# A change to a kernel

A Trainium2 kernel in raw Bass. Each change is traced through the code before it is run; then its result is given, and at the end why.

## The inputs

From the reference program:

~~~python
kernel_name = 'mk_decoder_postln_d1_seqx_r8_cc8c5e'
~~~

The reference program's inputs, by name, type and shape:

~~~text
x: float32 [32, 64, 256]
ctx_2048: float32 [32, 64, 256]
L0_attn_w_project: float32 [768, 256]
L0_attn_w_out: float32 [256, 256]
L0_xattn_Wq: float32 [64, 64]
L0_xattn_bq: float32 [64]
L0_xattn_Wk: float32 [64, 64]
L0_xattn_bk: float32 [64]
L0_xattn_Wv: float32 [64, 64]
L0_xattn_bv: float32 [64]
L0_xattn_Wo: float32 [64, 64]
L0_xattn_bo: float32 [64]
L0_ffn_w1: float32 [1024, 256]
L0_ffn_b1: float32 [1024]
L0_ffn_ln_g: float32 [1024]
L0_ffn_ln_b: float32 [1024]
L0_ffn_w2: float32 [256, 1024]
L0_ffn_b2: float32 [256]
~~~

## The kernel

This version passes the check below. Parts that the changes do not touch are left out, as marked.

~~~python
import itertools
from contextlib import ExitStack
import numpy as np
import concourse.bass as bass
from concourse import mybir
ALU = mybir.AluOpType
ACT = mybir.ActivationFunctionType
AXL = mybir.AxisListType
F32 = mybir.dt.float32
BF16 = mybir.dt.bfloat16
F16 = mybir.dt.float16
P = 128
D = 256
NPAIR = 16
SEQ = 64
SH, SD = 16, 16
XH, XC = 8, 8
# ... lines 18 to 23 left out
HALF, HH = 64, XH // 2
ROW_M = 6 * XC
K_MAX, K_EXP = ROW_M, ROW_M + 2
XW = ("qA", "qB", "kA", "kB", "v", "o")
XBIAS = ("qA", "qB", "kA", "kB", "v", "o")
ROTATED = XBIAS[0:4]
AHEAD = 14
LEAD = 1
class Pair:
    def __init__(self, turn, off):
        self.turn, self.off = turn, off
        self.v = 2 * turn + off
        self.p = off % 2
        self.uses = turn + off // 2
        self.ring, self.rounds = off % 3, off // 3
        self.slot, self.laps = off % 4, off // 4
    def plus(self, n):
        return Pair(self.turn, self.off + n)
class Event:
    def __init__(self, sem, steps):
        self.sem, self.steps = sem, steps
    def at(self, pair, step):
        return self.steps * pair.v + step
def build_layer(nc, x, xT, ctx, wpT, woT, xW, xB, rows, w1T, w2T, attn_tables, rotary_tables, out):
    with ExitStack() as outer:
        es = outer
        def sb(name, shape, dt=F32):
            return es.enter_context(nc.sbuf_tensor(name, shape, dt))
        def bank(name, dt=F32):
# ... lines 53 to 55 left out
        def event(name, steps=1):
            return Event(sem(name), steps)
# ... lines 58 to 60 left out
        ident, mask = att_tab[:, 0:P], att_tab[:, P:P + SEQ]
# ... lines 62 to 76 left out
        XALL = sb("XALL", [P, NPAIR, D])
        ones = sb("ones", [P, P])
        wsum, wtot = sb("wsum", [P, 2, 4]), sb("wtot", [P, 2])
        wmean, winv = sb("wmean", [P, 2]), sb("winv", [P, 2])
        amax, sumsq, rms = sb("amax", [P, NPAIR]), sb("sumsq", [P, NPAIR]), sb("rms", [P, NPAIR])
        ceil1, inv1 = sb("ceil1", [P, NPAIR]), sb("inv1", [P, NPAIR])
        mul1, deq1 = sb("mul1", [P, NPAIR]), sb("deq1", [P, NPAIR])
        halves = sb("halves", [P, NPAIR])
        rnd, rnd16, nrnd16 = sb("rnd", [P, 1]), sb("rnd16", [P, 1]), sb("nrnd16", [P, 1])
        identh = sb("identh", [P, P], F16)
        US = sb("US", [P, 2, D])
        RD = sb("RD", [P, 16])
        AN = sb("AN", [P, 2, 2, SEQ])
        AT = sb("AT", [P, D])
        Y2, st2, mv2, rs2 = sb("Y2", [P, D]), sb("st2", [P, 6]), sb("mv2", [P, 2]), sb("rs2", [P, 3])
        sqs = sb("sqs", [P, D])
        g_b = [bank(f"g_b{n}") for n in range(2)]
        ln1 = event("ln1", 7)
        u_sb, ut_ps, u_nrm = event("u_sb", 2), event("ut_ps", 2), event("u_nrm", 4)
        at_ps, at_sb, xo_ps = event("at_ps"), event("at_sb"), event("xo_ps")
        ln2 = event("ln2", 7)
        s_amax, s_sq = sem("s_amax"), sem("s_sq")
        s_st, s_pow = sem("s_st"), sem("s_pow")
        GROUPS = (slice(0, NPAIR - 2), slice(NPAIR - 2, NPAIR - 1), slice(NPAIR - 1, NPAIR))
        phase_a = outer.enter_context(ExitStack())
        es = phase_a
        X = sb("X", [P, 2, D])
        XT = sb("XT", [P, 2, 2, P])
        C = sb("C", [P, 4, D])
# ... lines 106 to 113 left out
        AO = sb("AO", [P, 2, P])
# ... lines 115 to 118 left out
        QA = sb("QA", [P, 6, HH, D], BF16)
        KA = sb("KA", [P, 6, HH, D], BF16)
        VA = sb("VA", [P, 2, 2, 2, XH, 32])
        MX = sb("MX", [P, 2, 2, HH, 2])
        MR = sb("MR", [64, P], BF16)
        PB = sb("PB", [P, 4, 2, D])
        mx_b = [bank(f"mx_b{n}") for n in range(2)]
        e_b = [bank(f"e_b{n}") for n in range(2)]
        u_b = bank("u_b")
# ... lines 128 to 131 left out
        s_ones, s_late = sem("s_ones"), sem("s_late")
# ... lines 133 to 136 left out
        qk_ps, qk_sb, km = event("qk_ps"), event("qk_sb"), [event(f"km{c}") for c in range(2)]
        vs_ps, vs_sb = event("vs_ps"), event("vs_sb", 3)
        crossed = sem("crossed")
        sc_ps, sc_sub = event("sc_ps"), event("sc_sub", 4)
        s_exp, s_sum, s_norm = event("s_exp", 2), event("s_sum", 2), event("s_norm")
        pt_ps, pt_sb = event("pt_ps", 2), event("pt_sb", 2)
        ao_ps, ao_sb, op_ps = event("ao_ps"), event("ao_sb"), event("op_ps")
        ro_ps = {n: event(n + "_ps") for n in "qk"}
        ro_sb = {n: event(n + "_rot", 2) for n in "qk"}
        split = {n: event(n + "_split", 5) for n in "qk"}
        xv_ps, xv_sb = event("xv_ps"), event("xv_sb")
# ... lines 148 to 151 left out
        mx_ps, mx_red = event("mx_ps", 16), event("mx_red", 16)
        mt_ps, mt_sb = event("mt_ps", 2), event("mt_sb", 4)
        e_ps, e_sb, pv = event("e_ps", 16), event("e_sb", 16), event("pv", 8)
        s_wabs, s_wtot, s_wq = sem("s_wabs"), sem("s_wtot"), sem("s_wq")
        s_wround, s_wclip = sem("s_wround"), sem("s_wclip")
        WEIGHTS = [((w1f, w1q, k // 4, k % 4), (w2f, w2q, k // 4, k % 4))[k // 4] for k in range(8)]
        W_SUM, W_TOTAL, W_ROUND = 2, 6, 7
# ... lines 159 to 161 left out
        def wait(eng, ev, pair, step):
            eng.wait_ge(ev.sem, ev.at(pair, step))
        def carry_wait():
            nc.vector.tensor_copy(unused[:], half[:])
        def real(pair):
            return 0 <= pair.v < NPAIR
        def fresh(pair):
            return real(pair) and pair.v > 2
        def has(pair, back):
            return not isinstance(pair.v, int) or pair.v >= back
        def tile_at(i, n):
            return i.plus(n // 16), n % 16
# ... lines 174 to 182 stand in the diff
            for u in range(2):
                last = nc.tensor.transpose(ps[:, P * u:P * u + P], AN[:, u].rearrange("p b c -> p (b c)"), ident)
            last.then_inc(at_ps.sem, 1)
        def x_out_proj(pe, i, ps):
            wait(pe, at_sb, i, 1)
            nc.tensor.matmul(ps[:, 0:D], xw["o"], AT[:, :], start=True, stop=True).then_inc(xo_ps.sem, 1)
        def at_copy(act, i, g):
            wait(act, at_ps, i, 1)
            if has(i, 1):
                wait(act, xo_ps, i.plus(-1), 1)
            nc.scalar.activation(AT[:, :], g_b[g][:, 0:D], ACT.Identity, bias=xb["v"]).then_inc(at_sb.sem, 1)
        def square_sum(act, i):
            wait(act, ln2, i, 7)
            if has(i, 1):
                act.wait_ge(s_sq, i.v)
            nc.scalar.activation(sqs[:].unsqueeze(1), XALL[:, bass.ds(i.v, 1), :], ACT.Square,
# ... lines 199 to 205 stand in the diff
                wait(dve, u_nrm, i.plus(-1), 4)
                wait(dve, at_ps, i.plus(-1), 1)
            nc.vector.reciprocal(RD[:].rearrange("p (u h) -> p u h", u=2).unsqueeze(3),
                                 sums[:, :, :, XC:XC + 1]).then_inc(u_nrm.sem, 1)
            wait(dve, u_nrm, i, 2 * b + 1)
            nc.vector.tensor_tensor(AN[:, :, b, :].rearrange("p u (h c) -> p u h c", c=XC), sums[:, :, :, 0:XC],
                                    RD[:].rearrange("p (u h) -> p u h", u=2).unsqueeze(3).broadcast_to([P, 2, XH, XC]),
                                    ALU.mult).then_inc(u_nrm.sem, 1)
        def norm2_stats(dve, i, g):
            wait(dve, xo_ps, i, 1)
            if has(i, 1):
                wait(dve, ln2, i.plus(-1), 7)
            wait(dve, ln1, i, 7)
            nc.vector.scalar_tensor_tensor(out=Y2[:].unsqueeze(1), in0=g_b[g][:, 0:D].unsqueeze(1), scalar=xb["o"],
                                           in1=XALL[:, bass.ds(i.v, 1), :], op0=ALU.add, op1=ALU.add).then_inc(ln2.sem, 1)
# ... lines 221 to 231 left out
        def rstd(pool, ev, i, mv, rs):
# ... lines 233 to 237 left out
            nc.gpsimd.tensor_scalar(rs[:, 2:3], mv[:, 0:1], rs[:, 1:2], -1.0, ALU.mult, ALU.mult).then_inc(ev.sem, 1)
        def mean_square(dve, n):
            c = GROUPS[n]
            dve.wait_ge(s_sq, c.stop)
            nc.vector.tensor_scalar(sumsq[:, c], sumsq[:, c], 1.0 / D, EPS, ALU.mult, ALU.add).then_inc(s_pow, 1)
# ... lines 243 to 246 left out
        def factors(dve, n):
            def link(ins, step):
                ins.then_inc(s_st, 1)
                dve.wait_ge(s_st, 5 * n + step)
            c = GROUPS[n]
            dve.wait_ge(s_pow, 2 * n + 2)
            link(nc.vector.tensor_tensor(ceil1[:, c], amax[:, c], rms[:, c], ALU.mult), 1)
            link(nc.vector.tensor_scalar(ceil1[:, c], ceil1[:, c], 1e-5, None, ALU.max), 2)
            link(nc.vector.reciprocal(inv1[:, c], ceil1[:, c]), 3)
            link(nc.vector.scalar_tensor_tensor(out=mul1[:, c], in0=inv1[:, c], scalar=127.0, in1=rms[:, c],
                                                op0=ALU.mult, op1=ALU.mult), 4)
            link(nc.vector.tensor_scalar(deq1[:, c], ceil1[:, c], wmean[:, 0:1], 1.0 / 127.0, ALU.mult, ALU.mult), 5)
        def bodies(eng, body):
            for k in range(-LEAD, NPAIR):
                body(Pair(0, k))
        @block.sync
        def _(sp):
# ... lines 264 to 277 left out
            def store_parts(n, j):
                if has(j, 2):
                    sp.wait_ge(expand[n][j.plus(-2).ring], NEXPAND * (j.plus(-2).rounds + 1))
                wait(sp, split[n], j, 5)
# ... lines 282 to 284 left out
            def expand_rows(n, j):
                if has(j, 3):
                    wait(sp, e_ps, j.plus(-3), 16)
                elif n == "k":
# ... lines 289 to 291 left out
                for e in range(2):
                    src = parts_hbm[n][j.p].rearrange("t (e c w) x -> e c t (w x)", e=2, c=XC)[e]
                    first = src[:, 0:1].broadcast_to([XC, 3, 2 * HH * D]) if n == "q" else src[:, 0:3]
                    for g, group in enumerate((first, src[:, 1:4])):
                        low = HALF * e + 3 * XC * g
                        sp.dma_start(dst[low:low + 3 * XC, 2 * j.ring:2 * j.ring + 2].rearrange("p b h x -> p (b h x)"),
# ... lines 298 to 311 left out
            p0, p1, p2, p3 = (Pair(0, a) for a in range(4))
# ... lines 313 to 326 left out
            def prologue():
# ... lines 328 to 336 left out
                sp.dma_start(row_tab[:], rows.rearrange("(a n) -> a n", a=1).broadcast_to([P, SEQ + D + 3 * INNER])).then_inc(ld_ffn, 16)
# ... lines 338 to 367 left out
        def _(pe):
            last_read = {}
            def use(bank, ev, pair, step):
                if bank.name in last_read:
                    pe.wait_ge(*last_read[bank.name])
                last_read[bank.name] = (ev.sem, ev.at(pair, step))
                return bank
            def qk_proj(a, bank):
                pe.wait_ge(ld_xT[a.p], 16 * (a.uses + 1))
                ps = use(bank, qk_sb, a, 1)
                for c in range(4):
                    for k in range(2):
                        last = nc.tensor.matmul(ps[:, P * c:P * c + P], wp[:, k, P * c:P * c + P],
                                                XT[:, a.p, k, :], start=k == 0, stop=k == 1)
                last.then_inc(qk_ps.sem, 1)
            def v_proj(a, bank):
                pe.wait_ge(ld_xT[a.p], 16 * (a.uses + 1))
                ps = use(bank, vs_sb, a, 3)
                for k in range(2):
                    last = nc.tensor.matmul(ps[:, 0:D], XT[:, a.p, k, :], wp[:, k, 2 * D:3 * D], start=k == 0, stop=k == 1)
                last.then_inc(vs_ps.sem, 1)
            def scores(a):
                banks = [use(g_b[r], sc_sub, a, 4 - r) for r in range(2)]
# ... lines 391 to 394 left out
                for c in range(2):
                    wait(pe, km[c], a, 1)
                    for r in range(2):
                        for b in range(2):
                            last = nc.tensor.matmul(g_b[r][SEQ * b:SEQ * b + SEQ, D * c:D * c + D],
# ... lines 400 to 402 left out
                last.then_inc(sc_ps.sem, 1)
            def transpose_p(a):
                wait(pe, s_norm, a, 1)
                for g in range(2):
                    ps = use(g_b[2 - g], pt_sb, a, g + 1)
                    for j in range(4):
                        h = 2 * (4 * g + j)
                        last = nc.tensor.transpose(ps[:, P * j:P * j + P],
                                                   SP[:, h:h + 2, :].rearrange("p h s -> p (h s)"), ident)
                    last.then_inc(pt_ps.sem, 1)
            def self_pv(a):
                ps = use(g_b[2], ao_sb, a, 1)
# ... lines 415 to 417 left out
                for j in range(8):
                    for b in range(2):
                        col = P * (j // 4) + SEQ * b
                        last = nc.tensor.matmul(ps[32 * (j % 4):32 * (j % 4) + 32, col:col + SEQ],
                                                VM[:, b, 32 * j:32 * j + 32], PT[:, j, SEQ * b:SEQ * b + SEQ],
                                                start=True, stop=True)
                last.then_inc(ao_ps.sem, 1)
            def out_proj(a):
                ps = use(g_b[1], ln1, a, 1)
                wait(pe, ao_sb, a, 1)
                for c in range(2):
                    last = nc.tensor.matmul(ps[:, 0:D], AO[:, c, :], wout[:, c, :], start=c == 0, stop=c == 1)
                last.then_inc(op_ps.sem, 1)
            def rotary_proj(n, bank, j):
# ... lines 432 to 438 left out
                ps = use(bank, ro_sb[n], j, 2)
                nc.tensor.matmul(ps[:, 0:D], xw[n + "A"], src, start=True, stop=True)
                nc.tensor.matmul(ps[:, D:2 * D], xw[n + "B"], src, start=True, stop=True).then_inc(ro_ps[n].sem, 1)
            def xv_proj(v):
                pe.wait_ge(ld_c[v.slot], 16 * (v.laps + 1))
                ps = use(g_b[1], xv_sb, v, 1)
                for s in range(2):
                    last = nc.tensor.matmul(ps[:, P * s:P * s + P], C[:, v.slot, P * s:P * s + P], xw["v"],
                                            start=True, stop=True)
                last.then_inc(xv_ps.sem, 1)
# ... lines 449 to 466 left out
            def max_transpose(i, b, g):
                ps = use(g_b[g], mt_sb, i, 2 * b + 2)
                wait(pe, mx_red, i, 8 * b + 8)
                nc.tensor.matmul(ps[0:16, 0:P], MX[:, b].rearrange("p e h u -> p (e h u)"), ident,
# ... lines 471 to 477 left out
            def exp_head(i, n, k):
                b, s4, sc, low = n // 8, (n // 4) % 2, (n // 2) % 2, HALF * (n % 2)
                h = 2 * s4 + k
                m = nc.tensor.matmul(e_b[n % 2][:, D * k:D * k + D],
                                     KA[low:low + K_EXP, 2 * i.ring + b, h, P * sc:P * sc + P],
                                     QA[low:low + K_EXP, 2 * i.ring + b, h, :], start=True, stop=True)
                if k == 1:
                    m.then_inc(e_ps.sem, 1)
            def pv_quad(i, m):
# ... lines 487 to 501 stand in the diff
                return 16 * v + 2 * m + 2 + late
            def weight_total(g):
                use(g_b[g], Event(s_wq, 0), Pair(0, 0), 1)
                pe.wait_ge(s_wabs, 8)
# ... lines 506 to 508 left out
            def body(i):
                prev, nxt, j, a = i.plus(-1), i.plus(1), i.plus(2), i.plus(3)
                for s in range(16):
# ... lines 512 to 523 left out
                        pv_quad(prev, 7)
                    if s == 1 and fresh(a):
                        qk_proj(a, g_b[2])
                    if s == 2 and real(i):
                        max_transpose(i, 1, 0)
                    if s == (2 if i.v >= 0 else 5) and real(j):
                        rotary_proj("q", g_b[1], j)
                    if s == 3 and real(prev):
                        u_transpose(pe, prev, 1, use(g_b[2], u_nrm, prev, 4))
                    if s == 4 and fresh(a):
                        scores(a)
                    if s == 5 and real(prev):
                        att_transpose(pe, prev, use(g_b[2], at_sb, prev, 1))
                    if s == 7 and real(nxt):
                        xv_proj(nxt)
                    if s == 9 and fresh(a):
                        rotary_proj("k", g_b[2], a)
                    if s == 9 and real(prev):
                        x_out_proj(pe, prev, use(g_b[1], ln2, prev, 1))
                    if s == 10 and real(nxt):
                        max_transpose(nxt, 0, 0)
                    if s == 12 and real(i.plus(4)):
                        v_proj(i.plus(4), g_b[0])
                    if s == 12 and real(a):
                        transpose_p(a)
                    if s == 13 and real(i):
                        u_transpose(pe, i, 0, use(g_b[1], u_nrm, i, 2))
                    if s == 13 and real(a):
                        self_pv(a)
                    if s == 13 and i.v == W_TOTAL:
                        weight_total(2)
                    if s == 15 and real(a):
                        out_proj(a)
                    for m in range(7):
                        if real(i) and pv_step(i.v, m) == 16 * i.v + s:
                            pv_quad(i, m)
            def prologue():
                p0, p1, p2 = (Pair(0, n) for n in range(3))
# ... lines 562 to 585 left out
            pv_quad(Pair(0, NPAIR - 1), 7)
        @block.scalar
        def _(act):
            def qk_copy(a, bank):
# ... lines 590 to 594 left out
                nc.scalar.activation(QK[:].rearrange("p c t -> p (c t)"), bank[:, :], ACT.Copy).then_inc(qk_sb.sem, 1)
            def v_copy(a, bank):
# ... lines 597 to 600 left out
                nc.scalar.activation(VS[:], bank[:, 0:D], ACT.Copy).then_inc(vs_sb.sem, 1)
                for b in range(2):
                    rows = slice(SEQ * b, SEQ * b + SEQ)
                    nc.scalar.activation(VM[rows, b].rearrange("p (j e f) -> p j e f", e=2, f=SD)[:, :, b],
                                         bank[rows, 0:D].rearrange("p (j e f) -> p j e f", e=2, f=SD)[:, :, b],
                                         ACT.Copy).then_inc(vs_sb.sem, 1)
# ... lines 607 to 610 left out
            def pt_copy(a):
                for g in range(2):
# ... lines 613 to 615 left out
                    nc.scalar.activation(PT[:, 4 * g:4 * g + 4, :].rearrange("p j t -> p (j t)"),
                                         g_b[2 - g][:, :], ACT.Copy).then_inc(pt_sb.sem, 1)
            def ao_copy(a):
# ... lines 619 to 621 left out
                nc.scalar.activation(AO[:].rearrange("p c t -> p (c t)"), g_b[2][:, 0:D], ACT.Copy).then_inc(ao_sb.sem, 1)
            def mt_copy(i, b, g):
# ... lines 624 to 626 left out
                    act.wait_ge(mrow[before.ring][1 - b], NMROW * (before.rounds + 1))
                nc.scalar.activation(MR[0:16, :], g_b[g][0:16, 0:P], ACT.Copy, scale=-1.0).then_inc(mt_sb.sem, 1)
            def exp_tile(i, n):
                wait(act, e_ps, i, n + 1)
                if has(i, 1) or n >= 4:
                    act.wait_ge(pv.sem, 8 * i.v + n // 2 - 1)
                nc.scalar.activation(PB[:, n % 4].rearrange("p e t -> p (e t)"), e_b[n % 2][:, :], ACT.Exp,
# ... lines 634 to 644 stand in the diff
            def xv_copy(v):
# ... lines 646 to 652 stand in the diff
            def weight_sum(n):
                w, q, k, c = WEIGHTS[n]
                act.wait_ge(ld_ffn, 48)
                nc.scalar.activation(q[:].rearrange("p k n -> p (k n)")[:, 512 * c:512 * c + 512], w[:, 512 * c:512 * c + 512],
                                     ACT.Abs, accum_out=wsum[:, k, c:c + 1]).then_inc(s_wabs, 1)
# ... lines 658 to 667 left out
            def prologue():
                p0, p1, p2 = (Pair(0, n) for n in range(3))
# ... lines 670 to 685 left out
                self_exp(p2, 0)
            def body(i):
                prev, nxt, j, a = i.plus(-1), i.plus(1), i.plus(2), i.plus(3)
                for s in range(16):
                    if real(i):
                        exp_tile(i, s)
                    if s == int(i.v == NPAIR - 1) and real(prev):
                        u_copy(prev, 1)
                    if s == 0 and real(j):
                        norm1(j)
                    if s == 0 and fresh(a):
                        qk_copy(a, g_b[2])
                    if s == 1 and real(i):
                        mt_copy(i, 1, 0)
                    if s == 5 and real(prev):
                        at_copy(act, prev, 2)
                    if s == 7 and real(nxt):
                        xv_copy(nxt)
                    if s == 7 and fresh(a):
                        self_exp(a, 1)
                        self_exp(a, 0)
                    if s == 8 + int(i.v >= NPAIR - 2) and real(i):
                        u_copy(i, 0)
                    if s == 9 and real(nxt):
                        mt_copy(nxt, 0, 0)
                    if s == 12 and real(a):
                        pt_copy(a)
                    if s == 13 and real(prev):
                        norm2(act, prev)
                    if s == 13 and real(a):
# ... lines 716 to 719 left out
                        square_sum(act, prev)
                    if s in (3, 11) and W_SUM <= i.v < W_SUM + 4:
                        weight_sum(2 * (i.v - W_SUM) + s // 8)
                    if s in (3, 11) and W_ROUND <= i.v < W_ROUND + 4:
                        weight_round(2 * (i.v - W_ROUND) + s // 8)
            prologue()
            bodies(act, body)
            u_copy(Pair(0, NPAIR - 1), 1)
        def k_mask(eng, ops, a, c, ev):
            wait(eng, qk_sb, a, 1)
            if has(a, 1):
                wait(eng, sc_ps, a.plus(-1), 1)
            ops.tensor_tensor(KM[:, c], QK[:, 2 + c, :].unsqueeze(1).broadcast_to([P, 4, P]),
                      kmask.unsqueeze(2).broadcast_to([P, 4, P]), ALU.mult).then_inc(ev[c].sem, 1)
        def ones_rows(ops, r):
# ... lines 735 to 737 left out
        def self_norm(eng, ops, a):
            wait(eng, s_sum, a, 2)
            ops.tensor_tensor(SP[:], SP[:], srec[:].unsqueeze(2).broadcast_to([P, SH, SEQ]),
                              ALU.mult).then_inc(s_norm.sem, 1)
        def split_parts(eng, ops, n, j):
            ev = split[n]
# ... lines 744 to 757 left out
        def _(dve):
# ... lines 759 to 764 left out
            def minus_max(a, r):
# ... lines 766 to 768 left out
                nc.vector.tensor_tensor(SP[:].rearrange("p (c r k) s -> p c r k s", c=2, r=2)[:, :, r],
                                        g_b[r][:, :].rearrange("p (c k s) -> p c k s", c=2, s=SEQ),
                                        smax[:].rearrange("p (c r k) -> p c r k", c=2, r=2)[:, :, r].unsqueeze(3)
                                        .broadcast_to([P, 2, 4, SEQ]), ALU.subtract).then_inc(sc_sub.sem, 1)
            def self_sum(a):
# ... lines 774 to 778 left out
                nc.vector.reciprocal(srec[:], ssum[:]).then_inc(s_sum.sem, 1)
# ... lines 780 to 789 left out
            def rotate(n, bank, j):
                wait(dve, ro_ps[n], j, 1)
                if has(j, 1):
                    wait(dve, split[n], j.plus(-1), 2)
                for m, tab in ((0, cos), (1, sin)):
                    nc.vector.scalar_tensor_tensor(out=rot[n][:, m, :], in0=bank[:, D * m:D * m + D],
                                                   scalar=xb[n + "AB"[m]], in1=tab[:],
                                                   op0=ALU.add, op1=ALU.mult).then_inc(ro_sb[n].sem, 1)
# ... lines 798 to 805 left out
            def mt_low(i, b, g):
                wait(dve, mt_sb, i, 2 * b + 1)
                nc.vector.scalar_tensor_tensor(out=MR[32:48, :], in0=g_b[g][0:16, 0:P], scalar=-1.0, in1=MR[0:16, :],
                                               op0=ALU.mult, op1=ALU.subtract).then_inc(mt_sb.sem, 1)
            def weight_clip(n, step):
                w, q, k, c = WEIGHTS[n]
                cols = slice(512 * c, 512 * c + 512)
                if step == 0:
# ... lines 814 to 820 stand in the diff
                dve.wait_ge(s_wtot, 1)
                nc.vector.tensor_reduce(wtot[:], g_b[2][:, 0:8].rearrange("p (k c) -> p k c", k=2), AXL.X, ALU.add).then_inc(s_wq, 1)
                dve.wait_ge(s_wq, 1)
                nc.vector.tensor_scalar(wmean[:], wtot[:], 1.0 / (D * INNER), 1e-5, ALU.mult, ALU.max).then_inc(s_wq, 1)
                dve.wait_ge(s_wq, 2)
                nc.vector.reciprocal(winv[:], wmean[:]).then_inc(s_wq, 1)
            dve.wait_ge(ld_att, 16)
            for r in range(2):
                own = slice(HALF * r, HALF * r + HALF)
                nc.vector.tensor_copy(identb[own, :].rearrange("p (b t) -> p b t", b=2),
                                      ident[own, own].unsqueeze(1).broadcast_to([HALF, 2, HALF])).then_inc(s_tab, 1)
            nc.vector.tensor_copy(maskb[:], mask.unsqueeze(1).broadcast_to([P, 8, SEQ])).then_inc(s_tab, 1)
            def body(i):
                prev, nxt, j, a = i.plus(-1), i.plus(1), i.plus(2), i.plus(3)
                for s in range(16):
                    ahead, n = tile_at(i, s + AHEAD)
                    if real(ahead):
                        max_tile(ahead, n)
                    if s == 2 and real(i):
                        mt_low(i, 1, 0)
                    if s == (2 if i.v >= 0 else 5) and real(j):
                        rotate("q", g_b[1], j)
                    if s == 3 and real(prev):
                        u_norm(dve, prev, 1, 2)
                    if s == 4 and fresh(a):
                        row_max(a, 1)
                        row_max(a, 0)
                        minus_max(a, 1)
                    if s == 7 and fresh(a):
                        minus_max(a, 0)
                    if s == 9 and real(a):
                        self_sum(a)
                    if s == 9 and real(a) and not fresh(a):
                        rotate("k", e_b[1], a)
                    if s == 10 and real(nxt):
                        mt_low(nxt, 0, 0)
                    if s == 10 and fresh(a):
                        rotate("k", g_b[2], a)
                    if s == 10 and real(prev):
                        norm2_stats(dve, prev, 1)
                    if s == 13 and real(i):
                        u_norm(dve, i, 0, 1)
                    if s == 14 and real(prev):
                        norm2_max(dve, prev)
                    if s == 15 and real(a):
                        norm1_stats(a)
                    if s == 14 and i.v == W_TOTAL:
                        weight_scale()
                    if s == 4 and i.v == NPAIR - 1:
# ... lines 870 to 877 stand in the diff
                row_max(p0, 1)
                row_max(p0, 0)
                minus_max(p0, 1)
                minus_max(p0, 0)
# ... lines 882 to 884 left out
                nc.vector.tensor_copy(identh[:], ident).then_inc(s_tab, 1)
# ... lines 886 to 900 left out
            prologue()
            bodies(dve, body)
        @block.gpsimd
        def _(pool):
# ... lines 905 to 914 stand in the diff
            pool.wait_ge(s_pad[0], 2)
            pool.wait_ge(ld_att, 16)
            def prologue():
                p0, p1, p2 = (Pair(0, n) for n in range(3))
# ... lines 919 to 930 left out
            def body(i):
# ... lines 932 to 941 left out
                if i.v == NPAIR - 1:
# ... lines 943 to 952 left out
        H = sb("H", [P, NPAIR, INNER])
# ... lines 954 to 960 left out
        sc = sb("sc", [P, NPAIR, 8])
# ... lines 962 to 964 left out
        qb, qt_ps, qt_sb = event("qb"), event("qt_ps"), event("qt_sb")
        f_ps, f_sb, silu, xb2 = event("f_ps"), event("f_sb"), event("silu"), event("xb2")
        gelu, hn, shift = event("gelu"), event("hn", 3), event("shift")
        zs, zg, yn, ymax, sqr = event("zs"), event("zg"), event("yn"), event("ymax"), event("sqr")
        s_base, s_root, fac = sem("s_base"), sem("s_root"), event("fac", 4)
        qd, q2_ps, q2_sb, z_ps = event("qd"), event("q2_ps"), event("q2_sb"), event("z_ps")
        zn, zshift, on = event("zn", 3), event("zshift"), event("on")
# ... lines 972 to 981 left out
        last = Pair(0, NPAIR - 1)
        TURNS1, TURNS2 = NPAIR + 3, NPAIR + 9
        def low_half(words):
            return words.bitcast(F16).rearrange("p (n two) -> p n two", two=2)[:, :, 0]
        def pair_at(t, lag):
            return Pair(0, t - lag) if 0 <= t - lag < NPAIR else None
# ... lines 988 to 990 left out
        DRAIN = NPAIR + LAG_G + 1
        ROOTS = list(itertools.accumulate(1 if t < DRAIN else 2 for t in range(TURNS2)))
        @block.scalar
        def _(act):
# ... lines 995 to 1004 left out
            def second_values(t):
# ... lines 1006 to 1013 left out
                if j:
# ... lines 1015 to 1017 left out
                    nc.scalar.activation(Q2[:, j.p, :], H[:, j.v, :], ACT.Identity, bias=rnd16[:],
                                         scale=sc[:, j.v, 6:7]).then_inc(qd.sem, 1)
                if i := pair_at(t, 4):
# ... lines 1021 to 1023 left out
                    nc.scalar.activation(SQ[:], H[:, i.v, :], ACT.Square, accum_out=sc[:, i.v, 0:1]).then_inc(sqr.sem, 1)
# ... lines 1025 to 1030 left out
            for t in range(TURNS1):
                first_values(t)
                if t == 1:
                    at_copy(act, last, 0)
                if t == 5:
                    norm2(act, last)
                    square_sum(act, last)
# ... lines 1038 to 1040 left out
        def _(pool):
            def turn(t):
                if i := pair_at(t, 4):
                    wait(pool, yn, i, 1)
                if (i := pair_at(t, 3)) and i.v != NPAIR - 1:
                    wait(pool, zs, i, 1)
                    nc.gpsimd.tensor_tensor(H[:, i.v, :], H[:, i.v, :], gam, ALU.mult).then_inc(zg.sem, 1)
                if z := pair_at(t, 8):
# ... lines 1049 to 1051 left out
                    nc.gpsimd.tensor_scalar(O[:, z.p, :], Z[:, z.ring, :], root[:, (z.v + LAG_Z) % 4, 2:3], nmz[:, z.p, 0:1],
                                            ALU.mult, ALU.add).then_inc(on.sem, 1)
# ... lines 1054 to 1061 left out
                elif BASES[t] > (BASES[t - 1] if t else 0):
# ... lines 1063 to 1067 left out
            rstd(pool, ln2, last, mv2, rs2)
            mean_power(pool, 2)
            for n in range(NPAIR):
                wait(pool, qb, Pair(0, n), 1)
# ... lines 1072 to 1075 left out
        def _(pe):
# ... lines 1077 to 1093 left out
            def second_product(j):
# ... lines 1095 to 1099 left out
                m.then_inc(q2_ps.sem, 1)
                wait(pe, q2_sb, j, 1)
                if has(j, 2):
                    wait(pe, zn, j.plus(-2), 1)
                for k in range(8):
                    m = nc.tensor.matmul(z_b[j.p][:, 0:D], Q2T[:, j.p, k, :], w2q[:, k, :], start=k == 0, stop=k == 7)
                m.then_inc(z_ps.sem, 1)
            pe.wait_ge(s_tab, 4)
            u_transpose(pe, last, 1, g_b[1])
            for t in range(TURNS1):
                if t == 2:
                    att_transpose(pe, last, g_b[0])
                if t == 3:
                    x_out_proj(pe, last, g_b[1])
                first_product(t)
            for n in range(NPAIR):
                second_product(Pair(0, n))
        @block.vector
        def _(dve):
            def quantise(i):
                if has(i, 2):
                    wait(dve, qt_ps, i.plus(-2), 1)
                nc.vector.tensor_scalar(QB[:, i.p, :], XALL[:, i.v, :], mul1[:, i.v:i.v + 1], ROUND16,
                                        ALU.mult, ALU.add).then_inc(qb.sem, 1)
            def first_bias(i):
# ... lines 1125 to 1127 left out
                nc.vector.scalar_tensor_tensor(out=YB[:, i.p, :], in0=f_b[i.p][:], scalar=deq1[:, i.v:i.v + 1],
                                               in1=b1r, op0=ALU.mult, op1=ALU.add).then_inc(f_sb.sem, 1)
            def row_added(j):
                if j.v == NPAIR - 1:
                    wait(dve, zs, j, 1)
                    nc.vector.tensor_tensor(H[:, j.v, :], H[:, j.v, :], gam, ALU.mult).then_inc(zg.sem, 1)
                wait(dve, zg, j, 1)
                nc.vector.tensor_tensor(H[:, j.v, :], H[:, j.v, :], bet, ALU.add).then_inc(yn.sem, 1)
            def row_ceiling(f, prev):
                nc.vector.tensor_scalar(sc[:, f.v, 4:5], sc[:, f.v, 1:2], prev[:, 1:2], 1e-5,
                                        ALU.mult, ALU.max).then_inc(fac.sem, 1)
            def row_inverse(f):
                wait(dve, fac, f, 1)
                nc.vector.reciprocal(sc[:, f.v, 5:6], sc[:, f.v, 4:5]).then_inc(fac.sem, 1)
            def row_factors(f, prev):
                wait(dve, fac, f, 2)
                nc.vector.tensor_scalar(sc[:, f.v, 6:7], sc[:, f.v, 5:6], prev[:, 1:2], 127.0,
                                        ALU.mult, ALU.mult).then_inc(fac.sem, 1)
                nc.vector.tensor_scalar(sc[:, f.v, 7:8], sc[:, f.v, 4:5], wmean[:, 1:2], 1.0 / 127.0,
                                        ALU.mult, ALU.mult).then_inc(fac.sem, 1)
            def shift_h(g, prev):
                if has(g, 2):
                    wait(dve, zs, g.plus(-2), 1)
                nc.vector.tensor_scalar(nmh[:, g.p, 0:1], mvh[:, g.p, 0:1], prev[:, 0:1], -1.0,
                                        ALU.mult, ALU.mult).then_inc(shift.sem, 1)
            def shift_z(o, prev):
                if has(o, 2):
                    wait(dve, on, o.plus(-2), 1)
                nc.vector.tensor_scalar(nmz[:, o.p, 0:1], mvz[:, o.p, 0:1], prev[:, 2:3], -1.0,
                                        ALU.mult, ALU.mult).then_inc(zshift.sem, 1)
            def base_n(s, t):
                wait(dve, sqr, s, 1)
                nc.vector.tensor_scalar(base[:, t % 2, 1:2], sc[:, s.v, 0:1], 1.0 / INNER, EPS,
                                        ALU.mult, ALU.add).then_inc(s_base, 1)
            def row_max_abs(j):
                wait(dve, yn, j, 1)
                nc.vector.tensor_reduce(sc[:, j.v, 1:2], H[:, j.v, :], AXL.X, ALU.max,
                                        apply_absolute_value=True).then_inc(ymax.sem, 1)
            def z_sum(z):
# ... lines 1167 to 1170 left out
                nc.vector.scalar_tensor_tensor(out=Z[:, z.ring, :], in0=z_b[z.p][:, 0:D], scalar=sc[:, z.v, 7:8],
                                               in1=XALL[:, z.v, :], op0=ALU.mult, op1=ALU.add).then_inc(zn.sem, 1)
# ... lines 1173 to 1235 left out
                    z_sum(z)
                    z_stats(z)
                    z_base(z, t)
            nc.vector.memset(base[:], 1.0).then_inc(s_base, 1)
            mean_square(dve, 1)
            for t in range(TURNS1):
                if t == 1:
                    u_norm(dve, last, 1, 1)
                if t == 4:
                    norm2_stats(dve, last, 1)
                    factors(dve, 1)
                if t == 7:
                    norm2_max(dve, last)
                    mean_square(dve, 2)
                if i := pair_at(t, 0):
# ... lines 1251 to 1258 left out
        def _(sp):
            for n in range(NPAIR):
                j = Pair(0, n)
                wait(sp, on, j, 1)
                sp.dma_start(out[j.v], O[:, j.p, :]).then_inc(st_o[j.p], 16)
            for p in range(2):
                sp.wait_ge(st_o[p], 16 * (NPAIR // 2))
def kernel(x, ctx_2048, L0_attn_w_project, L0_attn_w_out, L0_xattn_Wq, L0_xattn_bq, L0_xattn_Wk, L0_xattn_bk,
# ... lines 1267 to 1270 left out
    def flat(a):
        return np.ascontiguousarray(np.asarray(a))
    x = np.asarray(x)
    def by_parity(c):
        return c.reshape(HH, 2, XC).transpose(1, 2, 0).reshape(-1)
    chan = np.arange(XH * XC).reshape(XH, XC)
    plain = by_parity(chan)
    swap = by_parity(chan.reshape(XH, 2, XC // 2)[:, ::-1].reshape(XH, XC))
    inv_freq = (np.float32(1.0) / np.float32(10000.0) ** (np.arange(0, XC, 2, dtype=np.float32) / np.float32(XC)))
    angle = np.arange(D, dtype=np.float32)[:, None] * inv_freq[None, :].astype(np.float32)
    angle = np.concatenate([angle, angle], axis=-1).T
    sign = np.where(np.arange(XC) < XC // 2, -1.0, 1.0).astype(np.float32)[:, None]
    cos = np.tile(np.repeat(np.cos(angle), 2 * HH, axis=0), (2, 1))
    sin = np.tile(np.repeat(np.sin(angle) * sign, 2 * HH, axis=0), (2, 1))
    mask = np.where(np.arange(SEQ)[None, :] > (np.arange(P) % SEQ)[:, None], MASK, 0.0)
    kmask = (np.arange(P)[:, None] % HALF) // SD == np.arange(4)[None, :]
    weights = {"qA": np.asarray(L0_xattn_Wq)[plain], "qB": np.asarray(L0_xattn_Wq)[swap],
               "kA": np.asarray(L0_xattn_Wk)[plain], "kB": np.asarray(L0_xattn_Wk)[swap],
               "v": np.asarray(L0_xattn_Wv), "o": np.asarray(L0_xattn_Wo)}
    biases = {"qA": np.asarray(L0_xattn_bq)[plain], "qB": np.asarray(L0_xattn_bq)[swap],
# ... lines 1291 to 1303 stand in the diff
        "ctx": flat(ctx_2048).reshape(NPAIR, P, D),
        "wpT": flat(np.asarray(L0_attn_w_project).T), "woT": flat(np.asarray(L0_attn_w_out).T),
        "xW": cross_w, "xB": cross_b,
        "rows": flat(np.concatenate([np.asarray(v) for v in (L0_xattn_bv, L0_ffn_b2, L0_ffn_ln_g, L0_ffn_ln_b, L0_ffn_b1)])),
        "w1T": flat(np.asarray(L0_ffn_w1).T), "w2T": flat(np.asarray(L0_ffn_w2).T),
        "attn_tables": np.concatenate([np.eye(P), mask, kmask], axis=1).astype(np.float32),
        "rotary_tables": np.stack([cos, sin], axis=1).astype(np.float32),
# ... lines 1311 to 1314 left out
    aps["out"] = nc.dram_tensor("out_y", (NPAIR, P, D), F32, kind="ExternalOutput").ap()
    build_layer(nc, **aps)
    result = run_bass_kernel_spmd(nc, [{"in_" + n: a for n, a in arrays.items()}], core_ids=[0])
    return result.results[0]["out_y"].reshape(x.shape)
~~~

## The check

Each version is built for the chip and then run in the instruction-level simulator with its race detector on. The run must end, and the outputs must be finite and agree with the reference within bounds. A version can fail by a data race, a semaphore race, a deadlock, NaN or inf, wrong values, a read of memory that it has not written, or a refusal by the build. The simulator fills memory that was never written with NaN and refuses most reads of bytes that still belong to an earlier tile.

## Change 1, to the kernel above

~~~diff
--- before.py
+++ after.py
@@ -174,9 +174,7 @@
         def u_transpose(pe, i, b, ps):
             wait(pe, u_sb, i, b + 1)
             for u in range(2):
-                for s4 in range(2):
-                    q = 2 * u + s4
-                    last = nc.tensor.transpose(ps[:, P * q:P * q + P], US[:, s4, P * u:P * u + P], ident)
+                last = nc.tensor.transpose(ps[:, P * u:P * u + P], US[:, b, P * u:P * u + P], ident)
             last.then_inc(ut_ps.sem, 1)
         def att_transpose(pe, i, ps):
             wait(pe, u_nrm, i, 4)
@@ -199,7 +197,7 @@
                                  accum_out=sumsq[:, bass.ds(i.v, 1)]).then_inc(s_sq, 1)
         def u_norm(dve, i, b, g):
             wait(dve, ut_ps, i, b + 1)
-            sums = g_b[g][:, :].rearrange("p (u h c) -> p u h c", u=2, c=32)
+            sums = g_b[g][:, 0:D].rearrange("p (u h c) -> p u h c", u=2, c=16)
             if b == 1:
                 wait(dve, u_nrm, i, 2)
             elif has(i, 1):
@@ -487,15 +485,15 @@
                 b, s4, sc = m // 4, (m // 2) % 2, m % 2
                 if m % 4 == 0:
                     wait(pe, xv_sb, i, 1)
-                    if b == 1:
-                        wait(pe, u_sb, i, 1)
-                    elif has(i, 1):
-                        wait(pe, u_sb, i.plus(-1), 2)
+                    if has(i, 1):
+                        wait(pe, u_sb, i.plus(-1), b + 1)
                 wait(pe, e_sb, i, 2 * m + 2)
                 for j in range(4):
-                    last = nc.tensor.matmul(u_b[32 * j:32 * j + 32, D * s4:D * s4 + D],
-                                            VA[:, i.p, sc, b, 4 * s4 + j, :], PB[:, (2 * m + j % 2) % 4, j // 2, :],
-                                            start=sc == 0, stop=sc == 1)
+                    own = 32 * (4 * s4 + j) - 16 * s4
+                    last = nc.tensor.matmul(u_b[32 * j:32 * j + 32, D * b:D * b + D],
+                                            VA[:, i.p, sc, b].rearrange("p h c -> p (h c)")[:, own:own + 32],
+                                            PB[:, (2 * m + j % 2) % 4, j // 2, :],
+                                            start=s4 == 0 and sc == 0, stop=s4 == 1 and sc == 1)
                 last.then_inc(pv.sem, 1)
             def pv_step(v, m):
                 late = int(v >= NPAIR - 2)
@@ -634,11 +632,9 @@
                                      scale=XC ** -0.5).then_inc(e_sb.sem, 1)
             def u_copy(i, b):
                 wait(act, pv, i, 4 * b + 4)
-                if b == 1:
-                    wait(act, ut_ps, i, 1)
-                elif has(i, 1):
-                    wait(act, ut_ps, i.plus(-1), 2)
-                nc.scalar.activation(US[:].rearrange("p s t -> p (s t)"), u_b[:, :], ACT.Copy).then_inc(u_sb.sem, 1)
+                if has(i, 1):
+                    wait(act, ut_ps, i.plus(-1), b + 1)
+                nc.scalar.activation(US[:, b, :], u_b[:, D * b:D * b + D], ACT.Copy).then_inc(u_sb.sem, 1)
             def norm1(a):
                 wait(act, ln1, a, 6)
                 nc.scalar.activation(XALL[:, a.v, :], Y1[:], ACT.Identity, bias=rs1[:, 2:3], scale=rs1[:, 1:2]).then_inc(ln1.sem, 1)
@@ -646,7 +642,7 @@
                 wait(act, xv_ps, v, 1)
                 if has(v, 2):
                     wait(act, pv, v.plus(-2), 8)
-                act.wait_ge(s_ones, 1)
+                act.wait_ge(s_ones, 2)
                 nc.scalar.activation(VA[:, v.p].rearrange("p s b h c -> p (s b) h c")[:, :, :, 0:XC],
                                      g_b[1][:, 0:D].rearrange("p (q h c) -> p q h c", q=4, h=XH),
                                      ACT.Copy).then_inc(xv_sb.sem, 1)
@@ -814,7 +810,7 @@
                     dve.wait_ge(s_wround, n + 1)
                     nc.vector.tensor_scalar(w[:, cols], w[:, cols], ROUND, 1.0, ALU.subtract, ALU.min).then_inc(s_wclip, 1)
                 else:
-                    dve.wait_ge(s_wclip, 2 * n + 1)
+                    dve.wait_ge(s_wclip, 4 * (n // 2) + n % 2 + 1)
                     nc.vector.tensor_scalar(q[:].rearrange("p k n -> p (k n)")[:, cols], w[:, cols],
                                             -1.0, None, ALU.max).then_inc(s_wclip, 1)
             def weight_scale():
@@ -870,8 +866,10 @@
                         mean_square(dve, 0)
                     if s == 11 and i.v == NPAIR - 1:
                         factors(dve, 0)
-                    if s in (6, 8, 13, 14) and W_ROUND <= i.v < W_ROUND + 4:
-                        weight_clip(2 * (i.v - W_ROUND) + s // 12, s in (8, 14))
+                    if s == 1 and W_ROUND <= i.v - 1 < W_ROUND + 4:
+                        for step in range(2):
+                            for piece in range(2):
+                                weight_clip(2 * (i.v - 1 - W_ROUND) + piece, step)
             def prologue():
                 p0, p1, p2 = (Pair(0, n) for n in range(3))
                 k_mask(dve, nc.vector, p0, 0, km)
@@ -905,10 +903,11 @@
             for t, v in ((epsc, EPS), (half, -0.5)):
                 nc.gpsimd.memset(t[:], v).then_inc(s_init, 1)
             nc.gpsimd.memset(VM[:], 0.0).then_inc(s_init, 1)
-            nc.gpsimd.memset(VA[:], 1.0).then_inc(s_ones, 1)
+            for half_cols, v in ((0, 1.0), (1, 0.0)):
+                nc.gpsimd.memset(VA[:].rearrange("p a s b h (z c) -> p (a s b h) z c", z=2)[:, :, half_cols], v).then_inc(s_ones, 1)
             for t, v in ((ones, 1.0), (halves, -0.5), (rnd, ROUND), (rnd16, ROUND16), (nrnd16, -OFF16)):
                 nc.gpsimd.memset(t[:], v).then_inc(s_late, 1)
-            pool.wait_ge(s_ones, 1)
+            pool.wait_ge(s_ones, 2)
             pool.wait_ge(s_late, NLATE)
             pool.wait_ge(s_init, NINIT)
             ones_rows(nc.gpsimd, 0)
@@ -1291,13 +1290,14 @@
               "kA": np.asarray(L0_xattn_bk)[plain], "kB": np.asarray(L0_xattn_bk)[swap],
               "v": np.asarray(L0_xattn_bv), "o": np.asarray(L0_xattn_bo)}
     split = np.arange(2 * XC * 2 * HH).reshape(2 * XC, 2, HH).transpose(1, 0, 2).reshape(2, 64)
+    packed = np.arange(64).reshape(2, HH, XC).transpose(1, 0, 2).reshape(-1)
     cross_w, cross_b = np.zeros((P, len(XW), P), np.float32), np.zeros((P, len(XBIAS)), np.float32)
     for b in range(2):
         own = np.arange(64 * b, 64 * b + 64)
         for k, n in enumerate(XW):
-            cross_w[64 * b:64 * b + 64, k, split[b] if n in ROTATED else own] = weights[n].T
+            cross_w[64 * b:64 * b + 64, k, split[b] if n in ROTATED else own] = weights[n].T[packed] if n == "o" else weights[n].T
         for k, n in enumerate(XBIAS):
-            cross_b[split[b] if n in ROTATED else own, k] = biases[n]
+            cross_b[split[b] if n in ROTATED else own, k] = biases[n][packed] if n == "v" else biases[n]
     arrays = {
         "x": flat(x).reshape(NPAIR, P, D),
         "xT": flat(x.reshape(NPAIR, P, 2, P).transpose(0, 3, 2, 1)),
~~~

### Trace

1. The hunks in order.
- `u_transpose`: two transposes of `US[:, b, ...]` into `ps[:, 0:256]`, in place of four.
- `u_norm`: `sums` views `g_b[g][:, 0:D]` with c=16.
- `pv_quad`: the `u_sb` waits change; the output is `u_b[32j:32j+32, D*b:D*b+D]`; the stationary operand is a 32-column window of `VA` at `own`; one accumulation group spans four quads.
- `u_copy`: the `ut_ps` waits change; half of `u_b` is copied into `US[:, b, :]`.
- `xv_copy`: waits `s_ones >= 2`.
- `weight_clip`: step 1 waits `s_wclip >= 4*(n//2) + n%2 + 1`.
- DVE body: four clips at s == 1, one body later.
- Pool: two memsets of `VA`, each incrementing `s_ones`; Pool waits for 2.
- Host: `packed` permutes the rows of the "o" weight and the "v" bias.

2. Contents of `VA`. Each head has 32 columns. The view `(z c)` with z=2 gives 16 columns per half, so columns 0:16 become 1.0 and 16:32 become 0.0. The two memsets write disjoint bytes and together cover all of `VA`. `xv_copy` then overwrites columns 0:8. A head reads as 8 values, 8 ones, 16 zeros. `s_ones` ends at 2, and both printed waits now ask for 2, so `xv_copy` follows both memsets. Pool writes SBUF only, which is legal.

3. The windows. For s4=0, `own = 32*j`: head j, data first, zeros last. For s4=1, `own = 32*(4+j) - 16`. At j=0 this is 112:144, the zeros of head 3 followed by the data of head 4. At j=3 it is 208:240, inside 256. Output partitions 32j..32j+15 therefore receive head j and 32j+16..32j+31 receive head 4+j, each adding zeros to the other's rows. The moving operand `PB[:, (2m + j%2)%4, j//2, :]` is unchanged.

4. Accumulation flags. Can a `start` clear an open group? The Trainium skill, page "PSUM — Partial Sum Buffer", states that a first matmul clears the written-bits of the whole bank on the quadrants it writes and leaves the data. Quads m=0..3 form the group of b=0 with `start` at m=0; m=4..7 form the group of b=1 with `start` at m=4. Each j owns one quadrant. The b=0 group is complete at m=3 before m=4 clears its bits, and b=1 is complete at `pv_quad(prev, 7)` before the next m=0, as matmuls complete in program order. The sums survive.

5. Layout after the transpose. `US[:, b, P*u:P*u+P]` is 128 by 128; transposed, column 16*h' + c holds packed head h' = 2j + s4. `sums` has shape [P, 2, 8, 16]; column 8 is a ones column, so the denominator at `XC:XC+1` is right. In `AN` the packed index is 16j + 8*s4 + c, and the original channel is 32*s4 + 8j + c. `packed` reshapes to [s4, j, c] and transposes to [j, s4, c], which yields exactly that channel: index 8 maps to 32, index 16 to 8. The "o" rows and the "v" bias follow the same map, so the values agree.

6. `US` reuse. `u_copy(i, b)` writes `US[:, b]`, last read by `u_transpose(i-1, b)`, which raises `ut_ps` to 2(i-1)+b+1. The new wait asks for that count. The reader waits `u_sb` at 2i+b+1. Both directions are ordered.

7. `u_b`, same bytes. `pv_quad(i, 4b)` overwrites half b, last read by `u_copy(i-1, b)`; the wait `u_sb >= 2(i-1)+b+1` covers that read. `u_copy(i, b)` waits `pv >= 8i+4b+4`, the end of its own group. By address the halves are ordered.

8. `u_b`, same bank. `u_b` is one bank: columns 0:512 fp32 are 2 KiB per partition. Both halves lie in it, and both the copy and each quad touch all four quadrants. The Trainium skill, page "PSUM — Partial Sum Buffer", states that two engines on one bank and quadrant collide even at disjoint columns, and that guarding must go by bank. The removed lines did that: m=4 waited `u_sb(i, 1)`, m=0 waited `u_sb(i-1, 2)`. Does another wait order `u_copy(i, 0)` against `pv_quad(i, 4)`?

9. Pair 0 by hand. `u_copy(0, 0)` is issued at s=8, after `exp_tile(0, 8)`, and waits `pv >= 4`. `pv_step(0, 4)` is 10. `pv_quad(0, 4)` waits `xv_sb >= 1`, raised one body earlier, skips the `u_sb` wait since `has(0, 1)` is false, and waits `e_sb >= 10`. That count is raised by `exp_tile(0, 9)`, issued on ScalarE after the copy. The Trainium skill, page "PSUM — Partial Sum Buffer", gives the ScalarE queue as strict FIFO, so the copy is dispatched before that exp. It does not state that the later increment proves the copy complete, and no wait on `u_sb >= 1` stands between them on either engine in the printed lines. The order rests on issue order alone.

10. Middle pair, b=1. `u_copy(7, 1)` sits at s=0 of body 8, after `exp_tile(8, 0)`. `pv_quad(8, 0)` at step 2 waits `u_sb >= 15`, the copy (7, 0), and `e_sb >= 130`, from `exp_tile(8, 1)`. The count 16 is not awaited. Again only issue order separates the read from the write.

11. Late pairs. For i.v = 14, `8 + int(i.v >= NPAIR - 2)` puts `u_copy(14, 0)` at s=9, after `exp_tile(14, 9)`. `pv_quad(14, 4)` waits `e_sb >= 16*14 + 10 = 234`, which `exp_tile(14, 9)` raises before the copy starts, and `u_sb >= 28`, the copy (13, 1). The copy waits `pv >= 116`, met once quad 3 ends. Both are then free together: TensorE writes columns 256:512 while ScalarE reads 0:256 of the same bank. Here not even issue order helps. The same holds for `u_copy(15, 0)` at s=9 of body 15 against `pv_quad(15, 4)`, which waits `e_sb >= 250` and `u_sb >= 30`. A `u_sb` wait inside lines 512 to 523 is not printed and is not assumed. This is a bank conflict that nothing orders.

12. Weight clips. In body W_ROUND+1 the order is (0, step 0), (1, step 0), (0, step 1), (1, step 1), raising `s_wclip` to 1, 2, 3, 4. Step 1 waits 1 for n=0, 2 for n=1, 5 for n=2, 30 is not reached: n=7 waits 4*3+1+1 = 14, and its step 0 is increment 14. The total stays 16. `s_wround` for pieces n, n+1 is raised at s=3 and s=11 of the previous body, so no cycle forms. The last clips fall in body 11, inside the loop. `weight_round` is left out.

13. Deadlock. The new `u_sb` and `ut_ps` waits ask for counts lower than before, so they add no cycle.

14. Weighing. Values, flags, semaphore counts and `US` close. The bank conflict on `u_b` stays open: weakly from pair 0 onward, and without any order at pairs 14 and 15. The forecast is a data race, reported as a PSUM bank conflict between `u_copy` and `pv_quad`.

Verdict before the run: it fails with a data race (chance of passing: 20 in 100).

### Result

The version failed with a data race.

~~~text
PsumBankConflict: PSUM bank conflict (core 0): PE WRITE(u_b) and the earlier Activation READ(u_b) both use PSUM bank 6, partitions 0-31, and nothing orders them: the earlier instruction is Activation instruction #528 and engine PE is only synchronized with Activation instructions through #527.
Prior Instruction I-5996 : ACT Activation wait:S[ut_ps]>=27 out=[dt.float32@US_set:[[512, 128], [1, 256]]] in=[dt.float32@u_b_set:[[512, 128], [1, 256]], 0, 1, 0] func=ActivationFunctionType.Copy  update:S[u_sb]++1
Current Instruction I-4339 :  PE Matmult wait:S[e_sb]>=234 out=[dt.float32@u_b_set+256:[[512, 32], [1, 256]]] in=[dt.float32@PB_set:[[2048, 128], [1, 256]], dt.float32@VA_set+256:[[2048, 128], [1, 32]]] start_tensor_calc=True stop_tensor_calc=False tile_size=(128, 32) tile_position=(0, 0) 
~~~

## Trying a fix

Step 11 found this: `u_copy(14, 0)`, the READ with `ut_ps` >= 27, against `pv_quad(14, 4)`, the WRITE with `e_sb` >= 234. The relaxed `u_sb` wait in `pv_quad` must count the copy just issued: 2i + b, hence 29, which covers `u_copy(14, 1)` too.

~~~diff
--- before.py
+++ after.py
@@ -486,6 +486,6 @@
                 if m % 4 == 0:
                     wait(pe, xv_sb, i, 1)
-                    if has(i, 1):
-                        wait(pe, u_sb, i.plus(-1), b + 1)
+                    if has(i, 1) or b == 1:
+                        wait(pe, u_sb, i, b)
                 wait(pe, e_sb, i, 2 * m + 2)
                 for j in range(4):
~~~

Before each new group in `u_b`, TensorE now waits for the previous group's copy, at every pair including pair 0. The counts equal those of the passing kernel, and the copies keep their places in the ScalarE order, so no cycle should appear. The main risk is a fault that the conflict hid, in the phase after pair 15, in left-out weight code or in the packed channel order; the recounted layout makes that less likely. Chance of passing: 88 in 100.

The patched version passed the check.

The pass confirms the `u_b` repair and bears out the packed layout and the remaining waits under the check; the patched version was not run on a chip. The patch cures the fault and gives up the overlap of one half's copy with the other half's matmuls. The cause's "hence 29, which covers `u_copy(14, 1)` too" does not hold for the number: 29 counts `u_copy(14, 0)` only, and `u_copy(14, 1)` is covered because `pv_quad(15, 0)` waits for 30, from the same formula.

## Why change 1 failed

The deciding rule is the one that step 8 cites from the Trainium skill's page "PSUM — Partial Sum Buffer": a guard between two engines goes by bank and quadrant, so disjoint columns of `u_b` do not separate a copy from a matmul. Before the change, `wait(pe, u_sb, i, 1)` at `b == 1` and `wait(pe, u_sb, i.plus(-1), 2)` otherwise held each group behind the preceding copy, also where the late schedule moves that copy.

By that page a chip raises a collision error and the copy can read wrong data when the two overlap (not run).

The trace in hindsight. Step 11 decided it and named the reported pair; step 8 supplied the bank rule. One claim is not borne out: step 14 left the conflict open from pair 0 onward, on the doubt of steps 9 and 10, and the run reported no conflict before pair 14.

The result bears on that doubt for the checker only: its wording counts synchronization by Activation instruction number, so a wait on a later exp likely covers an earlier copy. The second pair of step 11, with `pv_quad(15, 4)`, was not reported; the patched version orders it as well. Step 11 assumed no further `u_sb` wait in the unprinted part of the TensorE body, and the message agrees for the reported pair. Step 12 rested on the left-out `weight_round`; the pass of the patched version shows no fault there.

To carry over. When a change splits one PSUM bank into column halves and relaxes waits to the same half, check each access of one half against every access of the other half by a different engine in the same quadrants, reads and writes alike. Do so again for the trips whose schedule is shifted, such as the last pairs.
